# A change to a kernel

A Trainium2 kernel in raw Bass. Each change is traced through the code before it is run; then its result is given, and at the end why.

## The inputs

From the reference program:

~~~python
kernel_name = 'mk_perceiver_d2_seqx_r8_659c73'
~~~

The reference program's inputs, by name, type and shape:

~~~text
x: float32 [128, 32, 128]
ctx_1024: float32 [128, 257, 128]
L0_xattn_qkv_w: float32 [384, 128]
L0_xattn_kv_y_w: float32 [256, 128]
L0_xattn_proj_w: float32 [128, 128]
L0_xattn_proj_b: float32 [128]
L0_xattn_q_norm_w: float32 [8]
L0_xattn_k_norm_w: float32 [8]
L0_attn_Wq: float32 [128, 128]
L0_attn_bq: float32 [128]
L0_attn_Wk: float32 [128, 128]
L0_attn_bk: float32 [128]
L0_attn_Wv: float32 [128, 128]
L0_attn_bv: float32 [128]
L0_attn_Wp: float32 [128, 128]
L0_attn_bp: float32 [128]
L0_attn_lambda_q1: float32 [8, 1, 8]
L0_attn_lambda_k1: float32 [8, 1, 8]
L0_attn_lambda_q2: float32 [8, 1, 8]
L0_attn_lambda_k2: float32 [8, 1, 8]
L0_ffn_gate_w: float32 [64, 128]
L0_ffn_w_gate: float32 [64, 96, 128]
L0_ffn_w_up: float32 [64, 96, 128]
L0_ffn_w_down: float32 [64, 128, 96]
L1_xattn_W_qa: float32 [8, 128, 128]
L1_xattn_b_qa: float32 [8, 128]
L1_xattn_W_ka: float32 [8, 128, 128]
L1_xattn_b_ka: float32 [8, 128]
L1_xattn_W_va: float32 [8, 128, 128]
L1_xattn_b_va: float32 [8, 128]
L1_xattn_W_qt: float32 [8, 128, 128]
L1_xattn_b_qt: float32 [8, 128]
L1_xattn_W_kt: float32 [8, 128, 128]
L1_xattn_b_kt: float32 [8, 128]
L1_xattn_W_vt: float32 [8, 128, 128]
L1_xattn_b_vt: float32 [8, 128]
L1_xattn_W_o: float32 [8, 128, 128]
L1_xattn_b_o: float32 [8, 128]
L1_xattn_W_ffn: float32 [8, 128, 128]
L1_xattn_b_ffn: float32 [8, 128]
L1_xattn_gamma: float32 [8, 128]
L1_xattn_beta: float32 [8, 128]
L1_xattn_gating_factor: float32 [8]
L1_attn_Wq: float32 [128, 128]
L1_attn_bq: float32 [128]
L1_attn_Wk: float32 [128, 128]
L1_attn_bk: float32 [128]
L1_attn_Wv: float32 [128, 128]
L1_attn_bv: float32 [128]
L1_attn_Wo: float32 [128, 128]
L1_attn_bo: float32 [128]
L1_ffn_ln1_g: float32 [128]
L1_ffn_ln1_b: float32 [128]
L1_ffn_w_qkv: float32 [128, 384]
L1_ffn_b_qkv: float32 [384]
L1_ffn_w_o: float32 [128, 128]
L1_ffn_b_o: float32 [128]
L1_ffn_ln2_g: float32 [128]
L1_ffn_ln2_b: float32 [128]
L1_ffn_gate_w: float32 [128, 8]
L1_ffn_gate_b: float32 [8]
L1_ffn_W1: float32 [8, 128, 512]
L1_ffn_b1: float32 [8, 512]
L1_ffn_W2: float32 [8, 512, 128]
L1_ffn_b2: float32 [8, 128]
~~~

## The kernel

This version passes the check below. Parts that the changes do not touch are left out, as marked.

~~~python
import concourse.bass as bass
from concourse import mybir
from contextlib import ExitStack
from concourse.alu_op_type import AluOpType as ALU
FP32 = mybir.dt.float32
FP32R = mybir.dt.float32r
ACT = mybir.ActivationFunctionType
AX = mybir.AxisListType
P = 128
B, N, D = 128, 32, 128
M = 257
BT = P // N
TILES = B // BT
SLOTS = 4
MANY = 8
WIDE = 512
LN_EPS, RMS_EPS = 1e-5, 1e-6
SQUARES = ["x_q", "x_k", "x_v", "c_k", "c_v", "x_o",
# ... lines 19 to 21 left out
           "m_q", "m_k", "m_v", "m_o"]
COLS = ["x_qn", "x_kn", "a_bq", "a_bk",
        "y_bqa", "y_bqas", "y_bqt", "y_bqts", "y_bka", "y_bkas", "y_bkt", "y_bkts", "y_gamma", "y_beta",
# ... lines 25 to 31 stand in the diff
        if k == name:
            return at, w
        at += w
    raise KeyError(name)
def load_four(nc, eng, row, at, top):
    return nc.values_load_multi_w_load_instructions(row[:, at:at + 4], engines=(eng,), min_val=0, max_val=top,
                                                     skip_runtime_bounds_check_because="the table is clamped when it is made")[1]
class Signal:
    def __init__(self, sem, per=1, first=0):
        self.sem, self.per, self.first = sem, per, first
    def upto(self, tile, n=None):
        return tile * self.per + (self.per if n is None else n) + self.first
    def given(self, tile, n=None):
        value = self.upto(tile, n)
        return not isinstance(value, int) or value > 0
def bc(ap, shape):
    return ap.broadcast_to(list(shape))
def copy(pool, out, in_, one):
    for _ in in_.shape[2:]:
        one = one.unsqueeze(1)
    return pool.tensor_tensor(out, in_, bc(one, in_.shape), ALU.mult)
def signals(nc, prefix, names):
    out = {}
    for item in names.split():
        name, *more = item.split(":")
        out[name] = Signal(nc.alloc_semaphore(name=f"{prefix}_{name}"), *map(int, more))
    return out
def release(nc, *groups):
    nc.clear_and_free_semaphores([signal.sem for group in groups for signal in group])
    nc.all_engine_barrier()
# ... lines 62 to 71 left out
def moments(dve, S, buf, slots, i, src, n="", after=None, each=True):
# ... lines 73 to 79 left out
            dve.wait_ge(S["done"].sem, S["done"].upto(t - len(slots)))
# ... lines 81 to 83 left out
    for s, t in slots:
        ins = dve.bn_aggr(mean[:, s, :], stats[:, s, :])
    ins.then_inc(S["mean" + n].sem, 1)
def normalize(dve, S, buf, slots, i, src, dst, n=""):
    _, mean, rstd = buf
# ... lines 89 to 91 left out
                          ALU.mult).then_inc(S["normed" + n].sem, 1)
def self_attention(nc, sh, prefix, cfg):
    x, W, cols, rows = sh["x"], sh["W"], sh["cols"], sh["rows"]
    ident, own4, quad = sh["ident"], sh["own4"], sh["quad"]
# ... lines 96 to 105 left out
    def row(k):
        return rows[:, ROWS.index(cfg[k]), :]
    twice = cfg.get("twice")
    S = signals(nc, prefix, "stats mean log rstd normed stats2 mean2 log2 rstd2 normed2 xT_turned xT qk_made q k "
                "kbd q_zeroed v_made vbd scored maxed shifted p inv p_turned pT mixed scaled biased o "
                "o_turned oT projected with_bias done:1:4")
    r = cfg.get("route")
    if r:
# ... lines 114 to 116 left out
        E, TOP, RK = r.E, r.TOP, P + r.E
    with ExitStack() as ctx:
        def sb(name, *shape):
            return ctx.enter_context(nc.sbuf_tensor(f"{prefix}_{name}", [P, SLOTS, *shape], FP32))
# ... lines 121 to 123 left out
        xn, xT = sb("xn", D), sb("xT", D)
# ... lines 125 to 131 left out
        if r:
            def rb(name, *shape):
                return ctx.enter_context(nc.sbuf_tensor(f"{prefix}r_{name}", [P, SLOTS, *shape], FP32))
# ... lines 135 to 144 left out
        ps = ctx.enter_context(nc.psum_tensor(f"{prefix}_ps", [P, SLOTS, 2, WIDE], FP32))
        block = ctx.enter_context(nc.Block())
# ... lines 147 to 164 left out
        if r:
            @block.sync
            def _(sp):
# ... lines 168 to 173 stand in the diff
                slots, _, _ = pair_of(j)
                for s, t in slots:
                    pe.wait_ge(R["normed"].sem, R["normed"].upto(t))
                    if j + 2 < STEPS:
                        pe.wait_ge(S["vbd"].sem, S["vbd"].upto(t + SLOTS))
# ... lines 179 to 184 left out
                    pe.wait_ge(R["xT"].sem, R["xT"].upto(t))
# ... lines 186 to 202 left out
                    pe.wait_ge(S["normed"].sem, S["normed"].upto(t))
                    pe.transpose(ps[:, s, 0, 0:P], xn[:, s, :], ident).then_inc(S["xT_turned"].sem, 1)
            def queries_and_keys(slots):
                for s, t in slots:
                    pe.wait_ge(S["xT"].sem, S["xT"].upto(t))
# ... lines 208 to 212 left out
            def values(slots):
                for s, t in slots:
                    for b in range(BT):
                        for h in range(HG):
                            mm = pe.matmul(ps[h * N:(h + 1) * N, s, 0, b * D:(b + 1) * D],
                                           xT[:, s, b * N:(b + 1) * N], w("v"), start=True, stop=True)
                    mm.then_inc(S["v_made"].sem, 1)
# ... lines 220 to 305 left out
                    act.wait_ge(S["xT_turned"].sem, S["xT_turned"].upto(t))
# ... lines 307 to 310 left out
                        act.activation(xT[:, s, :], ps[:, s, 0, 0:P], ACT.Copy).then_inc(S["xT"].sem, 1)
# ... lines 312 to 320 left out
                        act.activation(r_xT[:, s, :], ps[:, s, 0, 0:P], ACT.Copy).then_inc(R["xT"].sem, 1)
                    else:
                        act.activation(r_xT[:, s, :], ps[:, s, 0, 0:P], ACT.Identity, bias=r.bias, scale=r.scale)\
                            .then_inc(R["xT"].sem, 1)
# ... lines 325 to 395 left out
        def _(pool):
# ... lines 397 to 408 left out
                                       ALU.add).then_inc(S["done"].sem, 1)
# ... lines 410 to 412 left out
            def step(j, place, prev=True, more=True):
                if prev:
                    residual(slots_of(j - 1, 1 - place))
                keys(slots_of(j + 1, 1 - place))
            def finish():
                residual(slots_of(STEPS - 2, 0))
# ... lines 419 to 428 stand in the diff
        def _(dve):
            if cfg.get("lambda"):
                lam = ctx.enter_context(nc.sbuf_tensor(f"{prefix}_lam", [P, 1], FP32))
# ... lines 432 to 435 left out
            dve.sem_inc(S["done"].sem, SLOTS)
            acc = sh["acc"]
# ... lines 438 to 449 left out
            def values(slots):
                for s, t in slots:
                    dve.wait_ge(S["v_made"].sem, S["v_made"].upto(t))
                    v = ps[:, s, 0, :].rearrange("p (b h d) -> p b h d", b=BT, h=H)
                    dve.tensor_tensor(vbd[:, s, :, :, 0:HD], v, bc(quad.unsqueeze(1).unsqueeze(3), (P, BT, H, HD)),
                                      ALU.mult).then_inc(S["vbd"].sem, 1)
# ... lines 456 to 489 left out
                    dve.wait_ge(S["done"].sem, S["done"].upto(t - SLOTS))
# ... lines 491 to 495 left out
                    dve.wait_ge(S["done"].sem, S["done"].upto(t))
# ... lines 497 to 528 left out
                    ins = dve.tensor_tensor(r.bases[:, t, :], ps[:, s, 0, RK:RK + E], sh["region"][:, 0:E], ALU.add)
# ... lines 530 to 575 left out
                    .then_inc(R["share"].sem, 1)
                dve.wait_ge(R["share"].sem, R["share"].upto(j))
# ... lines 578 to 580 left out
                    dve.tensor_tensor(res[:, t, :], res[:, t, :], y1[:, s, :], ALU.add).then_inc(S["done"].sem, 1)
            def start():
                if r:
                    dve.tensor_copy(r.upper[:, :], sh["upper"])
# ... lines 585 to 643 left out
    step = Signal(nc.alloc_semaphore(name="lambda_step"))
# ... lines 645 to 664 left out
    x, W, cols, rows = sh["x"], sh["W"], sh["cols"], sh["rows"]
    ident, quad, pick, batch, same8 = sh["ident"], sh["quad"], sh["pick"], sh["batch"], sh["same8"]
# ... lines 667 to 678 left out
    S = signals(nc, "x", f"k_made:{BT} k_squared:{BT} kss:{BT} k_log:{BT} k_root:{BT} k:{BT} v_made:{BT} v:{BT} "
                f"kx_in:{BT} scored:{BT} maxed:{UN} exped:{UN} kept:{UN} turned:{UN} pT:{UN} mixed:{BT} "
                "stats mean log rstd normed xT_turned xT qk_made qk_squared qk_kept qkss qk_log qk_root qkn own_q "
                "q_wide own_made own_kept vx px_turned pxT mixed_all inv maskinv last_scaled spread spread_last masked halved "
                "summed o_made o_parts oT projected with_bias done")
    ctx_in = [Signal(nc.alloc_semaphore(name=f"x_ctx_in{s}"), 16) for s in range(2)]
    with ExitStack() as ctx:
        def sb(name, *shape):
            return ctx.enter_context(nc.sbuf_tensor(f"x_{name}", [P, *shape], FP32))
# ... lines 688 to 691 left out
        xn, xT = sb("xn", D), sb("xT", D)
# ... lines 693 to 706 left out
        ps_x = ctx.enter_context(nc.psum_tensor("x_ps_x", [P, WIDE], FP32))
        ps_y = ctx.enter_context(nc.psum_tensor("x_ps_y", [P, WIDE], FP32))
        block = ctx.enter_context(nc.Block())
# ... lines 710 to 725 left out
            def load(t, s):
                if S["v_made"].given(t - 2):
                    sp.wait_ge(S["v_made"].sem, S["v_made"].upto(t - 2))
                sp.dma_start(ctxT[:, s, :, :], d["ctx"][:, bass.ds(t * BT, BT), :]).then_inc(ctx_in[s].sem, 16)
# ... lines 730 to 807 left out
            def values(t, s, b):
                pe.wait_ge(S["k_log"].sem, S["k_log"].upto(t, b + 1))
                for c in range(MC):
                    mm = pe.matmul(ps_y[:, c * D:(c + 1) * D], ctxT[:, s, b, c * P:(c + 1) * P], w("c_v"),
                                   start=True, stop=True)
                mm.then_inc(S["v_made"].sem, 1)
# ... lines 814 to 819 left out
                pe.wait_ge(S["normed"].sem, S["normed"].upto(t))
                pe.transpose(ps_x[:, 0:P], xn[:, :], ident).then_inc(S["xT_turned"].sem, 1)
            def own_qk(t):
                pe.wait_ge(S["xT"].sem, S["xT"].upto(t))
# ... lines 824 to 944 left out
                act.wait_ge(S["xT_turned"].sem, S["xT_turned"].upto(t))
                act.activation(xT[:, :], ps_x[:, 0:P], ACT.Copy).then_inc(S["xT"].sem, 1)
# ... lines 947 to 1011 left out
                copy(pool, pl[:, s, 2 * p:2 * p + 2, b:b + 1], prob[:, p, :, ML:M], sh["one"]).then_inc(S["kept"].sem, 1)
# ... lines 1013 to 1077 left out
                    .then_inc(S["done"].sem, 1)
# ... lines 1079 to 1155 left out
                    dve.wait_ge(S["normed"].sem, S["normed"].upto(t - 1))
# ... lines 1157 to 1163 left out
                    dve.wait_ge(S["xT_turned"].sem, S["xT_turned"].upto(t - 1))
                dst = xn[:, :] if isinstance(t, int) else xn[:, :].unsqueeze(1)
                dve.tensor_scalar(dst, tile_of(x, t), mean[:, 0:1], rstd[:, :], ALU.subtract, ALU.mult)\
                    .then_inc(S["normed"].sem, 1)
# ... lines 1168 to 1250 left out
    x, W, cols, rows = sh["x"], sh["W"], sh["cols"], sh["rows"]
    ident, quad, pick, acc = sh["ident"], sh["quad"], sh["pick"], sh["acc"]
# ... lines 1253 to 1261 left out
    S = signals(nc, "y", f"ka_made:{BT} kt_made:{BT} ka_parts:{BT} kt_parts:{BT} ka:{BT} kt:{BT} v_made:{BT} v:{BT} "
                f"scored:{UN} maxed:{UN} exped:{UN} kept:{UN} turned:{UN} pT:{UN} mixed:{UN} "
                "stats mean log rstd normed z_kept xT_turned xT q_made q_parts qa qt wide_a wide_t last_made "
                "vl_biased vl pl_turned plT mixed_all inv maskinv masked o_made oT projected with_bias done "
                "last_zeroed last_kept row_masks:3 w_rounded ctx_rounded:4 ctx_split:4 rope_in gate_in gate_exped gate:4 "
                "weighed summed gathered")
    rows_in = [Signal(nc.alloc_semaphore(name=f"y_rows_in{s}"), 16 * TOP1) for s in range(2)]
    ctx_in = [Signal(nc.alloc_semaphore(name=f"y_ctx_in{s}"), 16) for s in range(2)]
    with ExitStack() as ctx:
        def sb(name, *shape, p=P, dt=FP32):
            return ctx.enter_context(nc.sbuf_tensor(f"y_{name}", [p, *shape], dt))
# ... lines 1273 to 1284 left out
        xn, xT = sb("xn", D), sb("xT", D)
# ... lines 1286 to 1295 left out
        picked, weighed, summed = sb("picked", 2, TOP1 * D), sb("weighed", TOP1, D), sb("summed", D)
        idy, w8, ys = sh["idy"], sh["w8"], d["ys"]
# ... lines 1298 to 1300 left out
        ps_x = ctx.enter_context(nc.psum_tensor("y_ps_x", [P, WIDE], FP32))
        ps_y = ctx.enter_context(nc.psum_tensor("y_ps_y", [P, WIDE], FP32))
        block = ctx.enter_context(nc.Block())
# ... lines 1304 to 1315 left out
            def load(t, s):
                if S["v_made"].given(t - 2):
                    sp.wait_ge(S["v_made"].sem, S["v_made"].upto(t - 2))
                sp.dma_start(ctxT[:, s, :, :], d["ctx"][:, bass.ds(t * BT, BT), :]).then_inc(ctx_in[s].sem, 16)
# ... lines 1320 to 1400 left out
            def values(t, s, j):
                pe.wait_ge(S["kt_parts"].sem, S["kt_parts"].upto(t, j + 1))
                for c in range(MC):
                    mm = products(pe, ps_x[:, c * 2 * D:(c + 1) * 2 * D], ctx_parts(s, j, c * P, (c + 1) * P),
                                  w_parts("y_va", "y_vt"))
                mm.then_inc(S["v_made"].sem, 1)
# ... lines 1407 to 1895 left out
def feed_forward(nc, sh):
    x, acc, W, cols, rows = sh["x"], sh["acc"], sh["W"], sh["cols"], sh["rows"]
    g, b = COLS.index("y_gamma"), COLS.index("y_beta")
    S = signals(nc, "z", "stats mean log rstd normed turned xT made biased relued done:1:8")
    with ExitStack() as ctx:
        def sb(name, *shape):
            return ctx.enter_context(nc.sbuf_tensor(f"z_{name}", [P, MANY, *shape], FP32))
        stats, mean, rstd, logv = sb("stats", 6), sb("mean", 2), sb("rstd", 1), sb("logv", 1)
        xn, xT, y1, y2 = sb("xn", D), sb("xT", D), sb("y1", D), sb("y2", D)
        ps = ctx.enter_context(nc.psum_tensor("z_ps", [P, MANY, WIDE], FP32))
        block = ctx.enter_context(nc.Block())
        @block.tensor
        def _(pe):
            with pe.Fori(0, TILES // MANY) as i:
                slots = [(s, i * MANY + s) for s in range(MANY)]
                for s, t in slots:
                    pe.wait_ge(S["normed"].sem, S["normed"].upto(t))
                    pe.transpose(ps[:, s, 0:P], xn[:, s, :], sh["ident"]).then_inc(S["turned"].sem, 1)
                for s, t in slots:
                    pe.wait_ge(S["xT"].sem, S["xT"].upto(t))
                    pe.matmul(ps[:, s, P:2 * P], xT[:, s, :], W[:, SQUARES.index("y_f"), :], start=True, stop=True)\
                        .then_inc(S["made"].sem, 1)
# ... lines 1918 to 1931 left out
        def _(pool):
            with pool.Fori(0, TILES // MANY) as i:
                for s in range(MANY):
                    t = i * MANY + s
                    pool.wait_ge(S["relued"].sem, S["relued"].upto(t))
                    pool.tensor_tensor(x[:, bass.ds(t, 1), :], x[:, bass.ds(t, 1), :], y2[:, s:s + 1, :], ALU.add)\
                        .then_inc(S["done"].sem, 1)
        @block.vector
        def _(dve):
            dve.sem_inc(S["done"].sem, MANY)
            with dve.Fori(0, TILES // MANY) as i:
                slots = [(s, i * MANY + s) for s in range(MANY)]
                moments(dve, S, (stats, mean, rstd), slots, i, lambda s, t: acc[:, t, :])
                normalize(dve, S, (stats, mean, rstd), slots, i, lambda s, t: acc[:, t, :], lambda s, t: xn[:, s, :])
                for s, t in slots:
                    dve.wait_ge(S["made"].sem, S["made"].upto(t))
                    dve.tensor_tensor(y1[:, s, :], ps[:, s, P:2 * P], rows[:, ROWS.index("y_bf"), :], ALU.add)\
                        .then_inc(S["biased"].sem, 1)
    release(nc, S.values())
E1, F1, TOP1 = 64, 96, 8
E2, F2, TOP2 = 8, 512, 2
GROUP = 4
GROUPS = TILES // GROUP
LOWEST = -3e38
REGION = B * N + P
BLOCK = P
BLOCKS, BLOCKS2 = 320, 72
# ... lines 1959 to 1964 stand in the diff
            return ctx.enter_context(nc.sbuf_tensor(f"{prefix}_{name}", [p, *shape], dt))
        BF = mybir.dt.bfloat16
        self.prefix, self.E, self.TOP, self.BLOCKS, self.LATE, self.xs = prefix, E, TOP, BLOCKS, LATE, xs
# ... lines 1968 to 1974 stand in the diff
        self.masks, self.bases = sb("masks", TILES, E, dt=BF), sb("bases", TILES, E)
# ... lines 1976 to 1986 stand in the diff
    zeroed = [Signal(nc.alloc_semaphore(name=f"{prefix}_zeroed{q}"), 16) for q in range(2)]
    FIRST = E * 3 // 4
    step = Signal(nc.alloc_semaphore(name=f"{prefix}_step"))
    with ExitStack() as ctx:
        def sb(name, *shape, dt=FP32, p=P):
            return ctx.enter_context(nc.sbuf_tensor(f"{prefix}_{name}", [p, *shape], dt))
        BF = mybir.dt.bfloat16
        cnt, cmp, nb, nb_bf = sb("cnt", 1, p=E), sb("cmp", STARTS, p=E), sb("nb", 1, p=E), sb("nb_bf", P, dt=BF, p=E)
# ... lines 1995 to 2001 stand in the diff
        def _(pe):
            pe.matmul(ps[0:E, 0, 0:1], r.carry_bf[:, :], r.ones[:, 0:1], start=True, stop=True)
            pe.matmul(ps[0:1, 4, 0:E], r.ones[:, 0:1], r.carry_bf[:, :], start=True, stop=True)\
                .then_inc(S["counted"].sem, 1)
            pe.wait_ge(S["blocks"].sem, S["blocks"].upto(0))
            pe.matmul(ps[0:E, 1, 0:1], r.upper[0:E, 0:E], nb_bf[:, 0:1], start=True, stop=True)
            pe.matmul(ps[:, 5, 0:E], nb_bf[:, :], r.upper[0:E, 0:E], start=True, stop=True).then_inc(S["first"].sem, 1)
            pe.wait_ge(S["ends"].sem, S["ends"].upto(0))
            pe.matmul(ps[0:1, 2, 0:BLOCKS], r.ones[0:E, 0:1], ind[:, :], start=True, stop=True)
            pe.matmul(ps[0:1, 3, 0:BLOCKS], nb_bf[:, 0:1], ind[:, :], start=True, stop=True).then_inc(S["started"].sem, 1)
        @block.sync
        def _(sp):
            sp.wait_ge(S["zeros"].sem, S["zeros"].upto(0))
            sp.wait_ge(S["tails"].sem, S["tails"].upto(0))
# ... lines 2016 to 2022 stand in the diff
            act.wait_ge(S["zeros"].sem, S["zeros"].upto(0))
            act.wait_ge(S["tails"].sem, S["tails"].upto(0))
            for e in range(FIRST, E):
                at = act.value_load(tails[0:1, e:e + 1], min_val=e * REGION, max_val=e * REGION + B * N)
                act.dma_start(xs[bass.ds(at, BLOCK), :], zeros[:, :]).then_inc(zeroed[1].sem, 16)
# ... lines 2028 to 2037 stand in the diff
            dve.scalar_tensor_tensor(tails[:, :], ps[0:1, 4, 0:E], -1.0, sh["region"][0:1, 0:E], ALU.add, ALU.add)\
                .then_inc(S["tails"].sem, 1)
# ... lines 2040 to 2049 left out
            dve.tensor_scalar(ind[:, :], sh["blocks"][0:E, 0:BLOCKS], last[:, 0:1], None, ALU.is_ge).then_inc(S["ends"].sem, 1)
            dve.wait_ge(S["started"].sem, S["started"].upto(0))
            dve.tensor_scalar(line[:, 0, :], ps[0:1, 2, 0:BLOCKS], float(REGION), None, ALU.mult)
            dve.tensor_scalar(line[:, 1, :], ps[0:1, 2, 0:BLOCKS], float(E - 1), None, ALU.min)
            dve.tensor_scalar(line[:, 2, :], ps[0:1, 2, 0:BLOCKS], float(E), None, ALU.is_lt)
            dve.tensor_tensor(line[:, 3, :], sh["blocks"][0:1, 0:BLOCKS], ps[0:1, 3, 0:BLOCKS], ALU.subtract).then_inc(step.sem, 1)
            dve.wait_ge(step.sem, step.upto(3))
# ... lines 2057 to 2064 stand in the diff
            dve.tensor_tensor(vals[:, :, :], r.bases[:, :, :], bc(shift[:, :].unsqueeze(1), (P, TILES, E)), ALU.add)\
                .then_inc(step.sem, 1)
            dve.wait_ge(step.sem, step.upto(6))
            dve.tensor_tensor(vals[:, :, :], vals[:, :, :], r.masks[:, :, :], ALU.mult).then_inc(step.sem, 1)
            dve.wait_ge(step.sem, step.upto(7))
            for t in range(TILES):
                ins = dve.max(tops[:, t, :], vals[:, t, :])
            ins.then_inc(step.sem, 1)
# ... lines 2073 to 2079 stand in the diff
            return ctx.enter_context(nc.sbuf_tensor(f"f_{name}", [p, *shape], dt))
        x, ident = sh["x"], sh["ident"]
        weights, tab = sb("weights", E1, 2 * F1 + D), r.tab
        xs, ys = d["xs"], d["ys"]
        held = Signal(nc.alloc_semaphore(name="f_weights_in"), 16)
        place_blocks(nc, sh, r, lambda act: act.dma_start(weights[:, :, :], d["w_one"]).then_inc(held.sem, 16))
        S = signals(nc, "fe", "xT_turned xT up_made silu hid h_turned hT down_made y_kept")
        x_in = [Signal(nc.alloc_semaphore(name=f"fe_x_in{s}"), 32) for s in range(RING)]
        y_out = [Signal(nc.alloc_semaphore(name=f"fe_y_out{s}"), 16) for s in range(RING)]
        with ExitStack() as inner:
            def sbi(name, *shape):
                return inner.enter_context(nc.sbuf_tensor(f"fe_{name}", [P, *shape], FP32))
            xg, yk = sbi("xg", RING, 2, D), sbi("yk", RING, 2, D)
            xT, hT = sbi("xT", 2, 2 * P), sbi("hT", 2, 2 * P)
            act_g, hid = sbi("act", 2, 2, F1), sbi("hid", 2, 2, F1)
            ps_x = inner.enter_context(nc.psum_tensor("fe_ps_x", [P, 2, WIDE], FP32))
# ... lines 2096 to 2102 left out
            def _(sp):
                at = {}
                def load(j):
                    s = j % RING
                    if j >= RING:
                        sp.wait_ge(S["xT_turned"].sem, S["xT_turned"].upto(j - RING))
                    if j % 2 == 0:
                        at[j], at[j + 1] = (lambda v: (v[0:2], v[2:4]))(
                            load_four(nc, mybir.EngineType.SP, tab[0:1, 0, :], 2 * j, E1 * REGION - BLOCK))
                    for c in range(2):
                        sp.dma_start(xg[:, s, c, :], xs[bass.ds(at[j][c], BLOCK), :]).then_inc(x_in[s].sem, 16)
                for j in range(PAIRS):
                    load(j)
# ... lines 2116 to 2168 left out
            def _(act):
# ... lines 2170 to 2182 left out
                def store(j):
                    s = j % RING
                    act.wait_ge(S["y_kept"].sem, S["y_kept"].upto(j))
                    act.dma_start(ys[j * 2 * BLOCK:(j + 1) * 2 * BLOCK, :].rearrange("(c p) d -> p c d", p=P),
                                  yk[:, s, :, :]).then_inc(y_out[s].sem, 16)
# ... lines 2188 to 2199 left out
            def _(dve):
# ... lines 2201 to 2213 left out
                def keep_y(j):
# ... lines 2215 to 2218 left out
                    dve.tensor_copy(yk[:, s, :, :], halves(ps_y, b, D)).then_inc(S["y_kept"].sem, 1)
                for j in range(-3, PAIRS):
                    if j + 3 < PAIRS:
                        keep_xT(j + 3)
                    if 0 <= j + 2 < PAIRS:
                        hidden(j + 2)
# ... lines 2225 to 2230 stand in the diff
    xs, ys = d["xs2"], d["ys2"]
# ... lines 2232 to 2253 stand in the diff
            block = inner.enter_context(nc.Block())
            @block.sync
            def _(sp):
                for j in range(BLOCKS2):
# ... lines 2258 to 2265 stand in the diff
                expert = {}
                def find(j):
                    expert[j // 4] = load_four(nc, mybir.EngineType.PE, tab[0:1, 1, :], j, E2 - 1)
                def turn_x(j):
                    b, s = j % 2, j % RING
# ... lines 2271 to 2277 stand in the diff
                    if j >= 2:
                        pe.wait_ge(S["up_kept"].sem, S["up_kept"].upto(j - 2))
                    pe.matmul(ps_u[:, b, :], xT[:, b, :], w1[:, bass.ds(expert[j // 4][j % 4], 1), :], start=True, stop=True)\
                        .then_inc(S["up_made"].sem, 1)
# ... lines 2282 to 2311 left out
            def _(act):
# ... lines 2313 to 2320 left out
                def relu(j):
                    b = j % 2
                    act.wait_ge(S["h_turned"].sem, S["h_turned"].upto(j))
                    if j >= 2:
# ... lines 2325 to 2350 stand in the diff
                        expert[j // 4] = load_four(nc, mybir.EngineType.DVE, tab[0:1, 1, :], j, E2 - 1)
                    dve.wait_ge(S["up_made"].sem, S["up_made"].upto(j))
                    if j >= 2:
                        dve.wait_ge(S["h_turned"].sem, S["h_turned"].upto(j - 2))
# ... lines 2355 to 2357 left out
                def keep_y(j):
                    b, s = j % 2, j % RING
                    dve.wait_ge(S["down_made"].sem, S["down_made"].upto(j))
                    if j >= RING:
                        dve.wait_ge(y_out[s].sem, y_out[s].upto(j // RING - 1))
                    dve.tensor_tensor(yk[:, s:s + 1, :], ps_y[:, b:b + 1, 0:D], b2[:, bass.ds(expert[j // 4][j % 4], 1), :], ALU.add)\
                        .then_inc(S["y_kept"].sem, 1)
                dve.wait_ge(held.sem, held.upto(0))
                for j in range(-2, BLOCKS2):
# ... lines 2367 to 2402 stand in the diff
                    sp.dma_start(table[:, n * RUN:(n + 1) * RUN, :], acc[:, n * RUN:(n + 1) * RUN, :])\
                        .then_inc(stored.sem, 16)
                sp.wait_ge(stored.sem, stored.upto(TILES // RUN - 1))
# ... lines 2406 to 2411 left out
def perceiver(nc, d, out, phases="xafybme"):
    with ExitStack() as ctx:
        def sb(name, shape):
            return ctx.enter_context(nc.sbuf_tensor(name, shape, FP32))
        sh = {}
        x = sb("x", [P, TILES, D])
        W = sb("W", [P, len(SQUARES), D])
        cols = sb("cols", [P, len(COLS)])
        rows = sb("rows", [P, len(ROWS), D])
        consts = sb("consts", [P, sum(CONSTS.values())])
        lam_in, lam_prod, lam_sum = sb("lam_in", [P, 256]), sb("lam_prod", [P, 128]), sb("lam_sum", [P, 32])
        sh.update(x=x, W=W, cols=cols, rows=rows, lam_in=lam_in[:, :], lam_prod=lam_prod[:, :],
                  lam_sum=lam_sum[:, :], acc=sb("acc", [P, TILES, D]), w8=sb("w8", [P, TILES, TOP1]),
                  idy=ctx.enter_context(nc.sbuf_tensor("idy", [P, TILES, TOP1], mybir.dt.uint32)))
        sh["lambda_capped"] = Signal(nc.alloc_semaphore(name="lambda_capped"))
        sh["lambda_exped"] = Signal(nc.alloc_semaphore(name="lambda_exped"))
        for k in CONSTS:
            at, n = const_offset(k)
# ... lines 2430 to 2442 left out
            def _(sp):
                sp.dma_start(x[:, :, :], d["x"].rearrange("(t p) d -> p t d", p=P)).then_inc(loaded, 16)
                sp.dma_start(W[:, 0:first, :], d["squares"][:, 0:first, :]).then_inc(loaded, 16)
                sp.dma_start(cols[:, :], d["cols"]).then_inc(loaded, 16)
                sp.dma_start(consts[:, :], d["consts"]).then_inc(loaded, 16)
                sp.dma_start(rows[:, 0:1, :], d["rows"][0:1, :].partition_broadcast(P)).then_inc(loaded, 16)
                sp.wait_ge(loaded, 80)
            @block.vector
            def _(dve):
                dve.memset(eps[:, 0:1], LN_EPS)
                dve.memset(eps[:, 1:2], RMS_EPS)
            @block.scalar
            def _(act):
                act.preload_act_table_set("natural_log_exp_and_others")
        if "x" in phases:
            cross_attention_one(nc, sh, d)
        with ExitStack() as routed:
            r = Routing(nc, routed, sh, d, "f", E1, TOP1, BLOCKS, 4, d["xs"], sh["acc"], d["gate_one"], None,
                        share=sh["w8"], idy=sh["idy"])
# ... lines 2462 to 2466 left out
        if "b" in phases:
            self_attention(nc, sh, "b", B_CFG)
        with ExitStack() as routed:
# ... lines 2470 to 2475 stand in the diff
    return w.reshape((w.shape[0] // 2, 2) + w.shape[1:])[:, ::-1].reshape(w.shape)
def _constants():
    import numpy as np
    p = np.arange(P)
    c = {
# ... lines 2481 to 2490 left out
        "one": np.ones((P, 1)),
        "upper": p[:, None] < p[None, :],
        "region": np.tile(np.arange(E1) * REGION + 1, (P, 1)),
# ... lines 2494 to 2499 stand in the diff
    inv = 1.0 / 10000.0 ** (np.arange(0, hd, 2, dtype=np.float32) / np.float32(hd))
    angle = np.arange(M, dtype=np.float32)[None, :] * inv.astype(np.float32)[p % hd % 8][:, None]
    sign = np.where(p % 2 == 0, -1.0, 1.0)[:, None]
    rope = np.stack([np.cos(angle), np.sin(angle) * sign], axis=1).astype(np.float32)
    return np.concatenate([c[k].astype(np.float32) for k in CONSTS], axis=1), rope
def _layout(i):
# ... lines 2506 to 2529 left out
    row = {"x_bo": i["L0_xattn_proj_b"], "a_bv": i["L0_attn_bv"], "a_bo": i["L0_attn_bp"],
# ... lines 2531 to 2549 left out
def kernel(**inputs):
    import concourse.bacc as _bacc
    from concourse.bass_utils import run_bass_kernel_spmd as _run
    nc = _bacc.Bacc("TRN2", target_bir_lowering=False, num_devices=1)
    arrays = _layout(inputs)
# ... lines 2555 to 2562 stand in the diff
    r = _run(nc, [{k + "_dram": v for k, v in arrays.items()}], core_ids=[0])
    return r.results[0]["out"].reshape(B, N, D)
~~~

## The check

Each version is built for the chip and then run in the instruction-level simulator with its race detector on. The run must end, and the outputs must be finite and agree with the reference within bounds. A version can fail by a data race, a semaphore race, a deadlock, NaN or inf, wrong values, a read of memory that it has not written, or a refusal by the build. The simulator fills memory that was never written with NaN and refuses most reads of bytes that still belong to an earlier tile. The race detector takes semaphore waits and drains, with what follows from them, as order. Queue order serves between TensorE's matmuls and transposes, except in the row-tile case below; on another engine it does not order a compute instruction's write after an earlier compute instruction's read, whatever the distance. It also counts as data races, when nothing orders them, two engines on one PSUM bank and 32-partition quadrant, reads included; two matmuls from different row tiles of one tiling mode into one bank and quadrant; and two Pool instructions in which different Q7 cores both read or both write the same 16 partitions, the cores being counted from each operand's start partition. A wait on an engine's compute instruction covers its earlier compute instructions. Most reads of SBUF or PSUM bytes last written under another tensor's name are refused, padding included.

## Change 1, to the kernel above

~~~diff
--- before.py
+++ after.py
@@ -25,7 +25,7 @@
         "b_bq", "b_bk", "m_bq", "m_bk", "m_g1", "m_b1", "m_g2", "m_b2"]
 ROWS = ["x_bo", "a_bv", "a_bo", "y_bva", "y_bvt", "y_bo", "y_bf", "b_bv", "b_bo", "m_bv", "m_bo"]
 CONSTS = {"ident": 128, "same8": 128, "head8": 16, "head16": 8, "head8s": 16, "head16q": 4, "quad": 16, "own4": 4, "own4s": 4,
-          "pick": 32, "batch": 4, "iota": 8, "one": 1, "upper": 128, "region": 64, "starts": 32, "blocks": 320}
+          "pick": 32, "batch": 4, "iota": 8, "one": 1, "upper": 128, "region": 64, "starts": 32, "blocks": 320, "places": 136}
 def const_offset(name):
     at = 0
     for k, w in CONSTS.items():
@@ -168,6 +168,8 @@
                 sp.dma_start(r.gate_w[:, :], r.gate_w_from).then_inc(R["gate_in"].sem, 16)
                 if not r.first:
                     sp.dma_start(r.gate_b[:, :], r.gate_b_from.partition_broadcast(P)).then_inc(R["gate_in"].sem, 16)
+                if r.load:
+                    r.load(sp)
         @block.tensor
         def _(pe):
             def route_logits(j):
@@ -419,10 +421,11 @@
                 residual(slots_of(STEPS - 1, 1))
             if r:
                 pool.memset(qT[:, :, :, :], 0.0).then_inc(S["q_zeroed"].sem, 1)
+                r.number(pool, sh)
                 for j in range(STEPS - r.LATE):
                     pool.wait_ge(R["slots"].sem, R["slots"].upto(j))
                     for t in (j * PAIR, j * PAIR + 1):
-                        r.scatter(pool, t)
+                        r.scatter(pool, t, sh)
                 return
             run(pool, start, step, finish)
         @block.vector
@@ -1959,6 +1962,7 @@
 PAIRS = BLOCKS // 2
 STARTS = B * N // BLOCK
 RING = 8
+LONG = D + 4
 class Routing:
     def __init__(self, nc, ctx, sh, d, prefix, E, TOP, BLOCKS, LATE, xs, normed, gate_w, gate_b, share=None, idy=None, scale=None, bias=None):
         def sb(name, *shape, dt=FP32, p=P):
@@ -1968,7 +1972,12 @@
         self.first, self.scale, self.bias = scale is None, scale, bias
         self.gate_w_from, self.gate_b_from = gate_w, gate_b
         self.gate_w, self.gate_b = sb("gate_w", E), sb("gate_b", E)
-        self.normed = sb("rows", TILES, D) if normed is None else normed
+        self.normed, self.copies, self.width = normed, None, D
+        if normed is None:
+            rows, self.copies, self.width = sb("rows", TILES, LONG), sb("copies", SLOTS, LONG), LONG
+            self.rows, self.normed = rows, rows[:, :, 0:D]
+            self.copied = Signal(nc.alloc_semaphore(name=f"{prefix}_copied"))
+            self.sent = [Signal(nc.alloc_semaphore(name=f"{prefix}_sent{c}"), 16) for c in range(SLOTS)]
         self.idx = sb("idx", TILES, 8, dt=mybir.dt.uint32)
         self.idy = sb("idy", TILES, 8, dt=mybir.dt.uint32) if idy is None else idy
         self.share = sb("share", TILES, TOP) if share is None else share
@@ -1976,11 +1985,35 @@
         self.carry, self.carry_bf = sb("carry", E), sb("carry_bf", E, dt=BF)
         self.upper, self.ones = sb("upper", P, dt=BF), sb("ones", P, dt=BF)
         self.tab = sb("tab", 2, BLOCKS, dt=mybir.dt.int32, p=1)
+        self.weights, self.load = None, None
         self.scattered = Signal(nc.alloc_semaphore(name=f"{prefix}_scattered"), 16)
-    def scatter(self, pool, t):
-        for k in range(self.TOP):
+    def number(self, pool, sh):
+        if self.copies is not None:
+            copy(pool, self.rows[:, :, D:LONG], bc(sh["places"][:, 0:TILES].unsqueeze(2), (P, TILES, LONG - D)), sh["one"])
+    def scatter(self, pool, t, sh):
+        def send(k, row, done):
             pool.indirect_dma_start(out=self.xs, out_offset=bass.IndirectOffsetOnAxis(ap=self.idx[:, t, k:k + 1], axis=0),
-                                    in_=self.normed[:, t, :], in_offset=None).then_inc(self.scattered.sem, 16)
+                                    in_=row, in_offset=None).then_inc(done.sem, 16)
+        if self.copies is None:
+            for k in range(self.TOP):
+                send(k, self.normed[:, t, :], self.scattered)
+            return
+        c = t % SLOTS
+        if t >= SLOTS:
+            pool.wait_ge(self.sent[c].sem, self.sent[c].upto(t // SLOTS - 1))
+        copy(pool, self.copies[:, c:c + 1, 0:D], self.normed[:, t:t + 1, :], sh["one"])
+        copy(pool, self.copies[:, c:c + 1, D:LONG], bc(sh["places"][:, TILES + t:TILES + t + 1].unsqueeze(2), (P, 1, LONG - D)),
+             sh["one"]).then_inc(self.copied.sem, 1)
+        pool.wait_ge(self.copied.sem, self.copied.upto(t))
+        send(0, self.rows[:, t, :], self.scattered)
+        send(1, self.copies[:, c, :], self.sent[c])
+    def all_sent(self, pool):
+        if self.copies is None:
+            pool.wait_ge(self.scattered.sem, self.scattered.upto(TILES * self.TOP - 1))
+            return
+        pool.wait_ge(self.scattered.sem, self.scattered.upto(TILES - 1))
+        for c in range(SLOTS):
+            pool.wait_ge(self.sent[c].sem, self.sent[c].upto(TILES // SLOTS - 1))
 def place_blocks(nc, sh, r, load):
     prefix, E, TOP, BLOCKS, xs, tab, idy = r.prefix, r.E, r.TOP, r.BLOCKS, r.xs, r.tab, r.idy
     S = signals(nc, prefix, "zeros tails counted cmp blocks first ends started table")
@@ -1995,7 +2028,7 @@
         shift, vals, tops = sb("shift", E), sb("vals", TILES, E), sb("tops", TILES, 8)
         last, ind = sb("last", 1, p=E), sb("ind", BLOCKS, dt=BF, p=E)
         line = sb("line", 4, BLOCKS, p=1)
-        tails, zeros = sb("tails", E, dt=mybir.dt.int32, p=1), sb("zeros", D)
+        tails, zeros = sb("tails", E, dt=mybir.dt.int32, p=1), sb("zeros", r.width)
         ps = ctx.enter_context(nc.psum_tensor(f"{prefix}_ps", [P, MANY, WIDE], FP32))
         block = ctx.enter_context(nc.Block())
         @block.tensor
@@ -2016,7 +2049,9 @@
             for e in range(FIRST):
                 at = sp.value_load(tails[0:1, e:e + 1], min_val=e * REGION, max_val=e * REGION + B * N)
                 sp.dma_start(xs[bass.ds(at, BLOCK), :], zeros[:, :]).then_inc(zeroed[0].sem, 16)
-            sp.wait_ge(zeroed[0].sem, zeroed[0].upto(FIRST - 1))
+            if r.copies is not None:
+                sp.dma_start(xs[E * REGION:E * REGION + BLOCK, :], zeros[:, :]).then_inc(zeroed[0].sem, 16)
+            sp.wait_ge(zeroed[0].sem, zeroed[0].upto(FIRST if r.copies is not None else FIRST - 1))
         @block.scalar
         def _(act):
             load(act)
@@ -2028,10 +2063,13 @@
             act.wait_ge(zeroed[1].sem, zeroed[1].upto(E - FIRST - 1))
         @block.gpsimd
         def _(pool):
-            pool.memset(zeros[:, :], 0.0).then_inc(S["zeros"].sem, 1)
+            ins = pool.memset(zeros[:, 0:D], 0.0)
+            if r.copies is not None:
+                ins = pool.memset(zeros[:, D:LONG], float(2 ** 20))
+            ins.then_inc(S["zeros"].sem, 1)
             for t in range(TILES - 2 * r.LATE, TILES):
-                r.scatter(pool, t)
-            pool.wait_ge(r.scattered.sem, r.scattered.upto(TILES * TOP - 1))
+                r.scatter(pool, t, sh)
+            r.all_sent(pool)
         @block.vector
         def _(dve):
             dve.wait_ge(S["counted"].sem, S["counted"].upto(0))
@@ -2057,8 +2095,15 @@
             dve.scalar_tensor_tensor(line[:, 0, :], line[:, 3, :], float(BLOCK), line[:, 0, :], ALU.mult, ALU.add)\
                 .then_inc(step.sem, 1)
             dve.wait_ge(step.sem, step.upto(4))
+            dve.tensor_copy(tab[:, 1, :], line[:, 1, :])
+            if r.copies is not None:
+                dve.scalar_tensor_tensor(line[:, 3, :], line[:, 0, :], float(-E * REGION), line[:, 2, :], ALU.add, ALU.mult)\
+                    .then_inc(step.sem, 1)
+                dve.wait_ge(step.sem, step.upto(5))
+                dve.tensor_scalar(tab[:, 0, :], line[:, 3, :], float(E * REGION), None, ALU.add).then_inc(S["table"].sem, 1)
+                dve.wait_ge(S["table"].sem, S["table"].upto(0))
+                return
             dve.tensor_tensor(tab[:, 0, :], line[:, 0, :], line[:, 2, :], ALU.mult)
-            dve.tensor_copy(tab[:, 1, :], line[:, 1, :])
             dve.scalar_tensor_tensor(shift[:, :], ps[:, 5, 0:E], float(BLOCK), sh["region"][:, 0:E], ALU.mult, ALU.subtract)\
                 .then_inc(step.sem, 1)
             dve.wait_ge(step.sem, step.upto(5))
@@ -2073,7 +2118,7 @@
             dve.wait_ge(step.sem, step.upto(8))
             dve.tensor_copy(idy[:, :, :], tops[:, :, :]).then_inc(S["table"].sem, 1)
             dve.wait_ge(S["table"].sem, S["table"].upto(0))
-    release(nc, S.values(), zeroed, [r.scattered, step])
+    release(nc, S.values(), zeroed, [r.scattered, step], [r.copied, *r.sent] if r.copies is not None else [])
 def experts_one(nc, sh, d, r):
     with ExitStack() as ctx:
         def sb(name, *shape, dt=FP32, p=P):
@@ -2225,6 +2270,17 @@
                     if j >= 0:
                         keep_y(j)
         release(nc, S.values(), x_in, y_out, [held])
+def expert_weights(nc, ctx, d, r):
+    def sb(name, *shape):
+        return ctx.enter_context(nc.sbuf_tensor(f"g_{name}", [P, *shape], FP32))
+    w1, w2, b1, b2 = sb("w1", E2, F2), sb("w2", E2, F2 // P, D), sb("b1", E2, F2), sb("b2", E2, D)
+    held = Signal(nc.alloc_semaphore(name="g_weights_in"), 64)
+    def load(sp):
+        sp.dma_start(w1[:, :, :], d["w1"]).then_inc(held.sem, 16)
+        sp.dma_start(w2[:, :, :, :], d["w2"]).then_inc(held.sem, 16)
+        sp.dma_start(b1[:, :, :], d["b1"].partition_broadcast(P)).then_inc(held.sem, 16)
+        sp.dma_start(b2[:, :, :], d["b2"].partition_broadcast(P)).then_inc(held.sem, 16)
+    r.weights, r.load = (w1, w2, b1, b2, held), load
 def experts_two(nc, sh, d, out, r):
     K = F2 // P
     x, acc, ident, cols = sh["x"], sh["acc"], sh["ident"], sh["cols"]
@@ -2232,22 +2288,17 @@
     with ExitStack() as ctx:
         def sb(name, *shape, dt=FP32, p=P):
             return ctx.enter_context(nc.sbuf_tensor(f"g_{name}", [p, *shape], dt))
-        share, idy, tab = r.share, r.idy, r.tab
-        w1, w2, b1, b2 = sb("w1", E2, F2), sb("w2", E2, K, D), sb("b1", E2, F2), sb("b2", E2, D)
-        held = Signal(nc.alloc_semaphore(name="g_weights_in"), 64)
-        def load(act):
-            act.dma_start(w1[:, :, :], d["w1"]).then_inc(held.sem, 16)
-            act.dma_start(w2[:, :, :, :], d["w2"]).then_inc(held.sem, 16)
-            act.dma_start(b1[:, :, :], d["b1"].partition_broadcast(P)).then_inc(held.sem, 16)
-            act.dma_start(b2[:, :, :], d["b2"].partition_broadcast(P)).then_inc(held.sem, 16)
-        place_blocks(nc, sh, r, load)
-        S = signals(nc, "ge", "xT_turned xT up_made up_kept h_turned hid down_made y_kept")
+        share, tab = r.share, r.tab
+        w1, w2, b1, b2, held = r.weights
+        place_blocks(nc, sh, r, lambda act: None)
+        S = signals(nc, "ge", "xT_turned xT up_made up_kept h_turned hid down_made y_kept placed")
         x_in = [Signal(nc.alloc_semaphore(name=f"ge_x_in{s}"), 16) for s in range(RING)]
         y_out = [Signal(nc.alloc_semaphore(name=f"ge_y_out{s}"), 16) for s in range(RING)]
         with ExitStack() as inner:
             def sbi(name, *shape):
                 return inner.enter_context(nc.sbuf_tensor(f"ge_{name}", [P, *shape], FP32))
-            xg, yk = sbi("xg", RING, D), sbi("yk", RING, D)
+            xg, yk = sbi("xg", RING, LONG), sbi("yk", RING, D)
+            place = inner.enter_context(nc.sbuf_tensor("ge_place", [P, RING], mybir.dt.uint32))
             xT, up_s, hid = sbi("xT", 2, P), sbi("up", 2, K, P), sbi("hid", 2, K, P)
             ps_x, ps_u, ps_h, ps_y = (inner.enter_context(nc.psum_tensor(f"ge_ps_{n}", [P, 2, WIDE], FP32))
                                       for n in ("x", "u", "h", "y"))
@@ -2258,8 +2309,9 @@
                     s = j % RING
                     if j >= RING:
                         sp.wait_ge(S["xT_turned"].sem, S["xT_turned"].upto(j - RING))
+                        sp.wait_ge(S["placed"].sem, S["placed"].upto(j - RING))
                     if j % 4 == 0:
-                        at = load_four(nc, mybir.EngineType.SP, tab[0:1, 0, :], j, E2 * REGION - BLOCK)
+                        at = load_four(nc, mybir.EngineType.SP, tab[0:1, 0, :], j, E2 * REGION)
                     sp.dma_start(xg[:, s, :], xs[bass.ds(at[j % 4], BLOCK), :]).then_inc(x_in[s].sem, 16)
             @block.tensor
             def _(pe):
@@ -2271,7 +2323,7 @@
                     pe.wait_ge(x_in[s].sem, x_in[s].upto(j // RING))
                     if j >= 2:
                         pe.wait_ge(S["xT"].sem, S["xT"].upto(j - 2))
-                    pe.transpose(ps_x[:, b, 0:P], xg[:, s, :], ident).then_inc(S["xT_turned"].sem, 1)
+                    pe.transpose(ps_x[:, b, 0:P], xg[:, s, 0:D], ident).then_inc(S["xT_turned"].sem, 1)
                 def up(j):
                     b = j % 2
                     pe.wait_ge(S["xT"].sem, S["xT"].upto(j))
@@ -2325,26 +2377,32 @@
                         act.wait_ge(S["down_made"].sem, S["down_made"].upto(j - 2))
                     act.activation(hid[:, b, :, :], ps_h[:, b, :].rearrange("p (k n) -> p k n", k=K), ACT.Relu)\
                         .then_inc(S["hid"].sem, 1)
-                def store(j):
-                    s = j % RING
-                    act.wait_ge(S["y_kept"].sem, S["y_kept"].upto(j))
-                    act.dma_start(ys[j * BLOCK:(j + 1) * BLOCK, :], yk[:, s, :]).then_inc(y_out[s].sem, 16)
                 for j in range(-3, BLOCKS2):
                     if j + 3 < BLOCKS2:
                         keep_xT(j + 3)
                     if 0 <= j + 1 < BLOCKS2:
                         relu(j + 1)
-                    if j >= 1:
-                        store(j - 1)
-                store(BLOCKS2 - 1)
-                for s in range(RING):
-                    act.wait_ge(y_out[s].sem, y_out[s].upto(BLOCKS2 // RING - 1))
             @block.gpsimd
             def _(pool):
                 pool.tensor_tensor(acc[:, :, :], acc[:, :, :], x[:, :, :], ALU.add)
+                for j in range(BLOCKS2):
+                    s = j % RING
+                    pool.wait_ge(S["placed"].sem, S["placed"].upto(j))
+                    pool.wait_ge(S["y_kept"].sem, S["y_kept"].upto(j))
+                    pool.indirect_dma_start(out=ys, out_offset=bass.IndirectOffsetOnAxis(ap=place[:, s:s + 1], axis=0),
+                                            in_=yk[:, s, :], in_offset=None).then_inc(y_out[s].sem, 16)
+                for s in range(RING):
+                    pool.wait_ge(y_out[s].sem, y_out[s].upto(BLOCKS2 // RING - 1))
             @block.vector
             def _(dve):
                 expert = {}
+                def keep_place(j):
+                    s = j % RING
+                    dve.wait_ge(x_in[s].sem, x_in[s].upto(j // RING))
+                    if j >= RING:
+                        dve.wait_ge(y_out[s].sem, y_out[s].upto(j // RING - 1))
+                    dve.tensor_tensor(place[:, s:s + 1], xg[:, s, D:D + 1],
+                                      sh["places"][:, TOP2 * TILES + j:TOP2 * TILES + j + 1], ALU.min).then_inc(S["placed"].sem, 1)
                 def keep_up(j):
                     b = j % 2
                     if j % 4 == 0:
@@ -2367,36 +2425,36 @@
                     if j + 2 < BLOCKS2:
                         keep_up(j + 2)
                     if j >= 0:
+                        keep_place(j)
                         keep_y(j)
         release(nc, S.values(), x_in, y_out, [held])
         S = signals(nc, "gg", "halved added")
-        SLOT, RUN = 8, 4
-        rows_in = [Signal(nc.alloc_semaphore(name=f"gg_rows_in{s}"), 16 * TOP2) for s in range(SLOT)]
+        RUN = 4
+        rows_in = [Signal(nc.alloc_semaphore(name=f"gg_rows_in{n}"), 16 * TOP2) for n in range(TILES // RUN)]
         stored = Signal(nc.alloc_semaphore(name="gg_stored"), 16)
-        picked = sb("picked", SLOT, TOP2, D)
+        picked = sb("picked", TOP2, TILES, D)
+        parts = ys[0:TOP2 * B * N, :].rearrange("(k t p) d -> p k t d", k=TOP2, p=P)
         with nc.Block() as block:
-            @block.gpsimd
-            def _(pool):
-                for t in range(TILES):
-                    s = t % SLOT
-                    if t >= SLOT:
-                        pool.wait_ge(S["added"].sem, S["added"].upto(t - SLOT))
-                    for k in range(TOP2):
-                        pool.indirect_dma_start(out=picked[:, s, k, :], out_offset=None, in_=ys,
-                                                in_offset=bass.IndirectOffsetOnAxis(ap=idy[:, t, k:k + 1], axis=0))\
-                            .then_inc(rows_in[s].sem, 16)
+            @block.scalar
+            def _(act):
+                for n in range(TILES // RUN):
+                    act.dma_start(picked[:, 1, n * RUN:(n + 1) * RUN, :], parts[:, 1, n * RUN:(n + 1) * RUN, :])\
+                        .then_inc(rows_in[n].sem, 16)
             @block.vector
             def _(dve):
                 for t in range(TILES):
-                    s = t % SLOT
-                    dve.wait_ge(rows_in[s].sem, rows_in[s].upto(t // SLOT))
-                    dve.scalar_tensor_tensor(acc[:, t, :], picked[:, s, 0, :], share[:, t, 0:1], acc[:, t, :], ALU.mult,
+                    if t % RUN == 0:
+                        dve.wait_ge(rows_in[t // RUN].sem, rows_in[t // RUN].upto(0))
+                    dve.scalar_tensor_tensor(acc[:, t, :], picked[:, 0, t, :], share[:, t, 0:1], acc[:, t, :], ALU.mult,
                                              ALU.add).then_inc(S["halved"].sem, 1)
                     dve.wait_ge(S["halved"].sem, S["halved"].upto(t))
-                    dve.scalar_tensor_tensor(acc[:, t, :], picked[:, s, 1, :], share[:, t, 1:2], acc[:, t, :], ALU.mult,
+                    dve.scalar_tensor_tensor(acc[:, t, :], picked[:, 1, t, :], share[:, t, 1:2], acc[:, t, :], ALU.mult,
                                              ALU.add).then_inc(S["added"].sem, 1)
             @block.sync
             def _(sp):
+                for n in range(TILES // RUN):
+                    sp.dma_start(picked[:, 0, n * RUN:(n + 1) * RUN, :], parts[:, 0, n * RUN:(n + 1) * RUN, :])\
+                        .then_inc(rows_in[n].sem, 16)
                 table = out.rearrange("(t p) d -> p t d", p=P)
                 for n in range(TILES // RUN):
                     sp.wait_ge(S["added"].sem, S["added"].upto((n + 1) * RUN - 1))
@@ -2470,6 +2528,7 @@
             g, b = COLS.index("m_g2"), COLS.index("m_b2")
             r = Routing(nc, routed, sh, d, "g", E2, TOP2, BLOCKS2, 1, d["xs2"], None, d["gate_two"], d["gate_b"],
                         scale=cols[:, g:g + 1], bias=cols[:, b:b + 1])
+            expert_weights(nc, routed, d, r)
             self_attention(nc, sh, "m", dict(M_CFG, route=r))
             experts_two(nc, sh, d, out, r)
 def _swap(w):
@@ -2494,6 +2553,7 @@
         "starts": np.tile(np.arange(STARTS) * BLOCK, (P, 1)),
         "blocks": np.tile(np.arange(BLOCKS), (P, 1)),
         "iota": np.tile(np.arange(E2), (P, 1)),
+        "places": p[:, None] + P * np.arange(TOP2 * TILES + BLOCKS2)[None, :],
         "batch": p[:, None] // N == np.arange(BT)[None, :],
     }
     hd = 16
@@ -2555,8 +2615,8 @@
     d = {k: nc.dram_tensor(k + "_dram", v.shape, mybir.dt.from_np(v.dtype), kind="ExternalInput").ap()
          for k, v in arrays.items()}
     d["xs"] = nc.dram_tensor("f_xs", (E1 * REGION, D), FP32, kind="Internal").ap()
-    d["xs2"] = nc.dram_tensor("g_xs", (E2 * REGION, D), FP32, kind="Internal").ap()
-    d["ys2"] = nc.dram_tensor("g_ys", (BLOCKS2 * BLOCK, D), FP32, kind="Internal").ap()
+    d["xs2"] = nc.dram_tensor("g_xs", (E2 * REGION + BLOCK, LONG), FP32, kind="Internal").ap()
+    d["ys2"] = nc.dram_tensor("g_ys", (TOP2 * B * N + BLOCKS2 * BLOCK, D), FP32, kind="Internal").ap()
     d["ys"] = nc.dram_tensor("f_ys", (BLOCKS * BLOCK, D), FP32, kind="Internal").ap()
     out = nc.dram_tensor("out", (B * N, D), FP32, kind="ExternalOutput").ap()
     perceiver(nc, d, out)
~~~

### Trace

1. Hunks in order.
- CONSTS gains "places", 136 columns.
- The `sync` block of `self_attention` calls `r.load(sp)`; its Pool block calls `r.number`, and `scatter` takes `sh`.
- LONG = 132. `Routing` gains `rows` [32,132], `copies` [4,132], `copied` and four `sent`, for route g only.
- `place_blocks` changes: `zeros` is `r.width` wide, one more zero DMA, a 2^20 memset, a new table branch, new waits, a longer release.
- `expert_weights` moves w1, w2, b1, b2 and `held` ahead of self-attention m.
- `experts_two` changes: `xg` is LONG wide, `place` and `placed` are new, ACT's store becomes a Pool scatter, and the gather becomes plain loads into `picked` [2,32,128].
- Host: `places` data, with xs2 and ys2 resized.

2. Sizes. TILES = 128/4 = 32, and TOP2*TILES+BLOCKS2 = 64+72 = 136, the declared width. REGION = 4224, so xs2 has 33792+128 rows. ys2 has 8192+9216 = 17408 rows.

3. `number`: does the broadcast fit? `rows[:, :, D:LONG]` is [P,32,4] and the input broadcasts to the same; `copy` unsqueezes `one` once to [P,1,1]. Values are p+128t, at most 4095. This is a Pool tensor_tensor in SBUF starting at partition 0, which is legal. The columns are disjoint from 0:D, which the normalisation writes.

4. `scatter`, t=0: c=0, no wait. Two copies fill `copies[:,0,:]` and the second increments `copied` to 1. The wait is for upto(0)=1, and it also covers `number`, an earlier Pool instruction. Both DMAs then read finished bytes. The read of `normed` follows the `slots` wait, as the DMA read did.
 t=4: c=0 waits `sent[0]` for 16, the DMA of t=0, so the overwrite is ordered by completion. t=29 is the last in the first block if STEPS is 16 (LATE=1). In `place_blocks`, range(30,32) continues: t=30 has c=2 and waits 7*16=112, the DMA of t=26. `all_sent` waits 32*16 on `scattered` and 8*16 on each `sent`, and there are exactly eight DMAs each. Each in-flight copy slot has its own semaphore.

5. Column 0 rows carry p+128t; the copy carries p+128(32+t). Both reach xs2 at `idx[:, t, k]`. Does k now matter where it did not? Formerly both k sent the same row, and `share` matched the order of `idy`, taken by `dve.max` over `(bases+shift)*mask`. That order is descending block position, hence descending expert. The lines producing `idx` are left out, but it has eight entries per tile and `region` starts at +1, so the same descending maximum over masked `bases` fits. `shift` only moves each expert's start and keeps expert order. Nothing printed contradicts this; the unseen lines cannot be settled further.

6. Zero rows. Pool memsets 0:D, then D:LONG with 2^20, and the second carries `zeros`; a wait on it covers the first. FIRST = 6: six tail DMAs plus the trash block make seven, and upto(6)=112 is right. Expert 7's tail ends by 7*4224+4096+128 = 33792, just before the trash block. For f, `zeros` is D wide and the wait stays at FIRST-1.

7. Table. `line[:,3,:]` is rewritten after the wait upto(4)=5, which covers its reader, the stt into line 0. It becomes (line0-33792)*valid, then +33792: a valid block gets its row, an invalid one gets 33792. All integers are below 2^24. The stt increments `step` to 6 and upto(5)=6 is awaited before the read. `tab[:,1,:]` is written earlier on DVE and is covered by `table`. After the return no `step` wait is left behind, and no other engine waits for the skipped ones in the printed lines. The load bound is now E2*REGION, and 33792+128 is the array's end.

8. Weights. Four DMAs give 64, and upto(0) of a 64-step Signal is 64. `held` is released once, with the ge group. `expert_weights` runs before self_attention, so `r.load` is set; for f it is None. The tensors live in `routed`, outside both users, so no name changes between the write and the read.

9. Space. The weights are 16+16+16+4 = 52 KiB, now beside self-attention's buffers. Known persistent parts (x 16, acc 16, rows 5.5, consts about 4, routing rows about 19) leave much of the 208 KiB, but most attention buffers are left out, so the total cannot be formed. Later `picked` takes 32 KiB, after `inner` has closed.

10. `experts_two`, load and place. j=0..7: no ring wait. j=8: SP waits `xT_turned` 1 and `placed` 1, so both readers of `xg[:,0,:]` are done. Can the DMA's increment disturb a wait on `x_in[0]`? PE and DVE have both passed theirs by then. `keep_place(j)` follows `keep_up(j+2)`, which needs load j+2, which needs `placed` of j-6: already given. Even load j+3 needs only j-5. No cycle arises.
 j=71: s=7, `x_in` upto(8)=144, nine loads in all.

11. `keep_place` operands: [P,1] float32 from `xg`, [P,1] from `places`, min, out uint32 in SBUF; all start at partition 0. The last column is 64+71=135. A padding row gives min(2^20, 8192+128j+p), unique per block and row, at most 17407. A token row keeps its value below 8192. Destinations are therefore unique within each DMA, as the DMA page in the Trainium skill requires, and across DMAs too.

12. Pool scatter j waits `placed` and `y_kept` j+1. Rewriting `place[:,s]` or `yk[:,s]` at j+8 waits `y_out[s]` upto((j+8)//8-1), which is DMA j. The increment of DMA j+8 follows both DVE waits. The final waits are upto(8)=144 for nine DMAs each. ACT's removed store left no waiter behind; `y_kept` now has Pool.
 Pool's accumulating `acc` add precedes these and, as before, is closed by the block's end and the release barrier.

13. Gather. `parts` row is k*4096+t*128+p, equal to the stored place. All 8192 rows are written, one per token and k, and Pool has awaited completion before the barrier. `rows_in[n]` gets 16 from SP and 16 from ACT; DVE waits for 32, the sum, so neither alone can satisfy it. Only the wait at t%4==0 is needed, since n covers four tiles. `picked` is never rewritten. SP issues its eight loads before waiting on `added`, so no cycle. `halved` still orders the two updates of `acc`.

14. Is anything read without being written? Trash rows come from the extra zero DMA, tails are 128 rows of all 132 columns, and `copies` is filled in both parts. `self.normed` is now a view, indexed as `[:, t, :]` and `[:, t:t+1, :]`, both valid. PE transposes `xg[:, s, 0:D]`, so the 2^20 never reaches the matmuls.

15. Weighing. No printed line yields a race, a hang or a wrong index. The riskiest new access is the scatter through `place` into ys2, closed by the `placed` and `y_kept` waits and by the `y_out[s]` wait before reuse. What is left is the space for 52 KiB during attention and the unseen order of `idx` against `share`. The forecast is a pass.

Verdict before the run: it passes the check (chance of passing: 86 in 100).

### Result

The version passed the check. It also gave the right result on a Trainium2 chip.

## Why change 1 passed

A near version failed with a semaphore race:

~~~text
SemaphoreRace: DVE (I-42184) waits for semaphore $115 gg_rows_in0 >= 16, which can be met by SP (I-42297) (incremented it to 16) and also by SP (I-42301) (incremented it to 80): on hardware the wait may pass after either.
~~~

From that version to this one:

~~~diff
--- before.py
+++ after.py
@@ -2431,5 +2431,5 @@
         S = signals(nc, "gg", "halved added")
         RUN = 4
-        rows_in = [Signal(nc.alloc_semaphore(name=f"gg_rows_in{k}"), 16) for k in range(TOP2)]
+        rows_in = [Signal(nc.alloc_semaphore(name=f"gg_rows_in{n}"), 16 * TOP2) for n in range(TILES // RUN)]
         stored = Signal(nc.alloc_semaphore(name="gg_stored"), 16)
         picked = sb("picked", TOP2, TILES, D)
@@ -2440,14 +2440,12 @@
                 for n in range(TILES // RUN):
                     act.dma_start(picked[:, 1, n * RUN:(n + 1) * RUN, :], parts[:, 1, n * RUN:(n + 1) * RUN, :])\
-                        .then_inc(rows_in[1].sem, 16)
+                        .then_inc(rows_in[n].sem, 16)
             @block.vector
             def _(dve):
                 for t in range(TILES):
                     if t % RUN == 0:
-                        dve.wait_ge(rows_in[0].sem, rows_in[0].upto(t // RUN))
+                        dve.wait_ge(rows_in[t // RUN].sem, rows_in[t // RUN].upto(0))
                     dve.scalar_tensor_tensor(acc[:, t, :], picked[:, 0, t, :], share[:, t, 0:1], acc[:, t, :], ALU.mult,
                                              ALU.add).then_inc(S["halved"].sem, 1)
-                    if t % RUN == 0:
-                        dve.wait_ge(rows_in[1].sem, rows_in[1].upto(t // RUN))
                     dve.wait_ge(S["halved"].sem, S["halved"].upto(t))
                     dve.scalar_tensor_tensor(acc[:, t, :], picked[:, 1, t, :], share[:, t, 1:2], acc[:, t, :], ALU.mult,
@@ -2457,5 +2455,5 @@
                 for n in range(TILES // RUN):
                     sp.dma_start(picked[:, 0, n * RUN:(n + 1) * RUN, :], parts[:, 0, n * RUN:(n + 1) * RUN, :])\
-                        .then_inc(rows_in[0].sem, 16)
+                        .then_inc(rows_in[n].sem, 16)
                 table = out.rearrange("(t p) d -> p t d", p=P)
                 for n in range(TILES // RUN):
~~~

The version passes because each semaphore on the last loads is waited on only at its full total. `rows_in` has one semaphore per run, made with `16 * TOP2` = 32. The SP load and the ACT load of run n each add 16 to `rows_in[n]`, and DVE waits `rows_in[t // RUN].upto(0)` = 32. No other increment exists on it, so 32 means that both halves of `picked` for those four tiles have landed.

The near version had one semaphore per k. All eight SP loads added to `rows_in[0]` with nothing between them, and DVE waited for 16, 32 and so on up to 128. The message shows `gg_rows_in0 >= 16` met by I-42297, at 16, and also by I-42301, at 80. With 16 per load, 80 is the fifth load's total. The ACT loads on `rows_in[1]` had the same form, though the message does not name them.

The rule comes from the message and from the Trainium skill's DMA page. A DMA completes as separate increments from up to 16 engines, so with several DMAs in flight on one semaphore a partial total does not say which has landed. The page reports stale data from this on trn2; the near version on a chip is not run.

The trace in hindsight. The forecast was right. Step 13 decided it: 16 from SP plus 16 from ACT equals the awaited 32, "so neither alone can satisfy it". Steps 4, 10 and 12 close the same risk for the `sent`, `x_in` and `y_out` rings: a slot's next DMA is issued only after the earlier total was awaited. Their totals recount to 112 and 128, 144, and 144.



Step 5 rested on left-out lines for the order of `idx` against `share`, and step 9 could not total the space. The pass settles both for this version: the build found room, and values in the wrong order would have shown. The chip run gave the right result as well.

To carry over. When gathers are replaced by several plain DMAs issued ahead, list for each semaphore all the DMAs that can be in flight on it. Check that each wait asks for the full total of those DMAs, leaving out only DMAs whose increments are ordered after the wait or after the increments that it counts, as one semaphore per run does here with none left out.
